# A change to a kernel

A Trainium2 kernel in raw Bass. Each change is traced through the code before it is run; then its result is given, and at the end why.

## The inputs

From the reference program:

~~~python
kernel_name = 'mk_gnn_preln_d4_gnn_r64_e9a030'
~~~

The reference program's inputs, by name, type and shape:

~~~text
x: float32 [100000, 128]
src: int32 [25000]
dst: int32 [25000]
edge_attr_128: float32 [25000, 128]
edge_attr_2: float32 [25000, 2]
L0_gnn_W_gea: float32 [128, 128]
L0_gnn_W_lin: float32 [128, 128]
L0_gnn_gamma: float32 [128]
L0_gnn_beta: float32 [128]
L1_gnn_W_lin: float32 [128, 128]
L1_gnn_att: float32 [4, 32]
L1_gnn_W_eb: float32 [4, 1]
L1_gnn_bias: float32 [128]
L1_gnn_W_res: float32 [128, 128]
L2_gnn_W: float32 [128, 384]
L3_gnn_W_l: float32 [128, 128]
L3_gnn_W_r: float32 [128, 128]
L3_gnn_b_l: float32 [128]
~~~

## The kernel

This version passes the check below. Parts that the changes do not touch are left out, as marked.

~~~python
import concourse.bass as bass
from concourse import mybir
from contextlib import ExitStack, contextmanager
f32 = mybir.dt.float32
bf16 = mybir.dt.bfloat16
i32 = mybir.dt.int32
ALU = mybir.AluOpType
ACT = mybir.ActivationFunctionType
AX = mybir.AxisListType
P = 125
J = 8
B = P * J
C = 128
H = 4
HC = C // H
# ... lines 16 to 19 left out
SLOPE = 0.2
NST = 4
NH = 3
START = 64
FIRST = 16
FAR = 1e30
# ... lines 26 to 63 left out
def gnn_program(nc, x, src_pt, dst_pt, run_last, run_last_before, run_end_before, dst_next_pt, src_row, dst_row, dst_prev_row,
                edge_attr, edge_attr2_pt, w_gea, w_lin0, w_lin0_t, gamma, beta, w_lin1, att, w_eb, bias1, w_res1,
                w_self2, w_fwd2, w_bwd2, w_l3, w_r3, b_l3, out):
    N, E = x.shape[0], edge_attr.shape[0]
    NB, EIT, T = N // B, E // B, E // P
    assert NB * B == N and EIT * B == E and NB == 4 * EIT
    CW = C + 1
    PE_, DV, AC, GP, SP_ = nc.tensor, nc.vector, nc.scalar, nc.gpsimd, nc.sync
    def dram(name, shape, dt=f32):
        return nc.dram_tensor(name, shape, dt, kind="Internal").ap()
    slot_of = dram("slot_of", [N, 1], i32)
# ... lines 75 to 78 left out
    apart_row = dram("apart_row", [1, E])
# ... lines 80 to 98 left out
        sem = nc.alloc_semaphore(name)
# ... lines 100 to 103 left out
    def sem_of(ctx, name):
        return ctx.enter_context(cleared_semaphore(name))
    def dma_sem(ctx, name):
        sem = sem_of(ctx, name)
# ... lines 108 to 111 left out
        for sem in primed:
# ... lines 113 to 117 left out
        for n, sem in enumerate(fresh):
# ... lines 119 to 125 left out
    def keep(name, shape, dt=f32):
        return top.enter_context(nc.sbuf_tensor(name, shape, dt))
# ... lines 128 to 138 left out
    src_i = keep("src_i", [P, T], i32)
    dst_i = keep("dst_i", [P, T], i32)
    R = J + 1
# ... lines 142 to 156 left out
    with ExitStack() as ctx:
        def tile(name, shape, dt=f32):
            return ctx.enter_context(nc.sbuf_tensor(name, shape, dt))
# ... lines 160 to 171 left out
        after, after_col = tile("after", [1, EIT + 1]), tile("after_col", [EIT, 1])
# ... lines 173 to 234 left out
            def step(ins):
                n[0] += 1
                ins.then_inc(dve, 1)
                v.wait_ge(dve, START + n[0])
# ... lines 239 to 289 left out
    def pipeline(eng, period, steps, count=EIT, tail=0):
        steps = sorted(((s // period, s % period, r, what) for s, r, what in steps), key=lambda t: t[1:3])
        first, last = min(t[0] for t in steps), max(t[0] for t in steps)
        def peeled(n):
            for back, _, _, what in steps:
                if 0 <= n - back < count:
                    what(eng, n - back)
        for n in range(first, last):
            peeled(n)
        end = max(last, count + first - tail)
        if end > last:
            with eng.Fori(last, end) as i:
                for back, _, _, what in steps:
                    what(eng, i - back if back else i)
        for n in range(end, count + last):
            peeled(n)
    class Stage:
        def __init__(self, ctx, tag, units, when=None, period=None, gram_bank=None, banks=4):
# ... lines 308 to 467 left out
    class Tick:
# ... lines 469 to 487 left out
        def place(self, stage, at, before=None, back=1):
# ... lines 489 to 516 left out
        def load(self, sp, i):
# ... lines 518 to 526 left out
        def moves(self, at={}):
            s = self.stage
            steps = [(s.when[self.k[0]] + 3 - s.period, 0, self.load)]
            last = at.get("store", (s.when[self.k[3]] + 3, 0))
            return steps + ([(*last, self.store)] if self.s_stored is not None else [])
    def wait_sw(pool, sem, value):
        pool.wait_ge(sem, value)
        pool.sem_inc(pool_passed, 1)
    def wait_sp(sp, sem, value):
        sp.wait_ge(sem, value)
        sp.sem_inc(sp_passed, 1)
    def gather(to, table, index):
        return GP.indirect_dma_start(out=to, out_offset=None, in_=table,
                                     in_offset=bass.IndirectOffsetOnAxis(ap=index, axis=0))
    def scatter(table, index, of, limit):
        return GP.indirect_dma_start(out=table, out_offset=bass.IndirectOffsetOnAxis(ap=index, axis=0), in_=of,
                                     in_offset=None, bounds_check=limit, oob_is_err=False)
# ... lines 544 to 547 left out
    def bcast_row(t, i, n):
        return t[:, bass.ds(i * B, B)].to_broadcast([n, B])
    class Chain:
        def __init__(self, sem, steps):
            self.sem, self.steps, self.n, self.i, self.eng = sem, steps, 0, None, None
        def start(self, eng, i):
            assert self.n in (0, self.steps), self.n
            self.eng, self.i, self.n = eng, i, 0
            return self.step
        def step(self, ins):
            self.n += 1
            assert self.n <= self.steps
            ins.then_inc(self.sem, 1)
            self.eng.wait_ge(self.sem, self.i * self.steps + (self.n + START))
        def passed(self, eng, i):
            eng.wait_ge(self.sem, i * self.steps + (self.steps + START))
    NAMED = HALF
    class Runs:
        def __init__(self, ctx, tag, V, width, drow, s_row, carry_bank, banks, stored=None):
# ... lines 567 to 585 left out
        def load(self, sp, i):
# ... lines 587 to 594 left out
        def take_rows(self, v, i):
# ... lines 596 to 599 left out
        def equalities(self, v, i):
# ... lines 601 to 650 left out
    with ExitStack() as ctx:
# ... lines 652 to 655 left out
        t_bank, c_bank = (ctx.enter_context(nc.psum_tensor("A_" + n, [128, 512], f32)) for n in ("T", "carry"))
# ... lines 657 to 667 left out
        st = Stage(ctx, "A", [uU, grams[0], uV, *grams[1:]], gram_bank=gram_bank, banks=3)
        pl = st.plan
        gate = tile("gate", [P, J, C])
        V = tile("V", [P, J, 2 * C])
        junk = tile("junk", [P, J, P])
        upper = tile("upper", [P, P])
        drow, srow = tile("drow", [P, B], i32), tile("srow", [P, B], i32)
# ... lines 675 to 684 left out
        src8, dst8 = tile("src8", [P, J], i32), tile("dst8", [P, J], i32)
        once8, slot8 = tile("once8", [P, NAMED], i32), tile("slot8", [P, NAMED], i32)
        s_upper, s_set = sem_of(ctx, "A_upper_set"), sem_of(ctx, "A_constants_set")
        s_gl, s_dr, s_sr = sem_of(ctx, "A_gate_loaded"), sem_of(ctx, "A_dst_row"), sem_of(ctx, "A_src_row")
# ... lines 689 to 692 left out
        runs = Runs(ctx, "A", V, 2 * C, drow, s_dr, c_bank[:, 0:2 * C], [t_bank], stored=s_eqst)
# ... lines 694 to 698 left out
        s_cols, s_map = sem_of(ctx, "A_source_columns"), dma_sem(ctx, "A_slot_named")
# ... lines 700 to 704 left out
        def _(pool):
# ... lines 706 to 727 left out
            def fetch_targets(pool, i):
                pool.wait_ge(s_v, FIRST + i * (16 * J))
                GP.tensor_copy(dst8[:, :], dst_i[:, bass.ds(i * J, J)]).then_inc(s_cols2, 1)
# ... lines 731 to 733 left out
                for j in range(J):
                    gather(xv[:, j, :], x[:, :], dst8[:, j:j + 1]).then_inc(s_v, 16)
# ... lines 736 to 738 left out
            pool.wait_ge(s_map, FIRST + 16 * NAMED * EIT)
        @block.sync
        def _(sp):
# ... lines 742 to 754 left out
            def load_targets(sp, i):
                wait_sp(sp, runs.s_eq, START + i)
                sp.dma_start(drow[:, :], bcast_row(dst_row, i, P)).then_inc(s_dr, 16)
            def load_sources(sp, i):
                wait_sp(sp, s_cnt, START + i)
                sp.dma_start(srow[:, :], bcast_row(src_row, i, P)).then_inc(s_sr, 16)
# ... lines 761 to 787 left out
        def _(v):
# ... lines 789 to 796 left out
            def repeats(v, i):
# ... lines 798 to 808 left out
                DV.scalar_tensor_tensor(out=once_i[:, bass.ds(i * J, J)], in0=again[:, bass.ds(i * J, J)],
                                        scalar=float(N), in1=s8[:, :], op0=ALU.mult, op1=ALU.add).then_inc(s_once, 1)
            def add_h(v, i, k, to, x_, s_stored):
                v.wait_ge(s_stored, START + i * 32)
                v.wait_ge(st.s_norm, START + i * (2 * pl.n) + 2 * k + 2)
                DV.tensor_tensor(to[:, :, :], x_[:, :, :], st.h[k % NH][:, :, 0:C], ALU.add).then_inc(st.s_xh, 1)
            def add_u(v, i):
                add_h(v, i, kU, a0b["S"], xu, s_sta["S"])
            def end_u(v, i):
                v.wait_ge(s_gate, START + i + 1)
                for half in range(2):
                    ps = st.part(v, i, kU, half, 1)
                    sl = slice(half * HALF, half * HALF + HALF)
                    DV.tensor_tensor(V[:, sl, C:2 * C], ps, V[:, sl, 0:C], ALU.mult).then_inc(st.s_done["D"], 1)
# ... lines 823 to 833 left out
            def finish(v, i):
# ... lines 835 to 841 left out
                DV.tensor_tensor(hh[:, :, :], agg[:, :, :], yb["D"][:, :, :], ALU.add).then_inc(s_ag, 1)
# ... lines 843 to 851 left out
        def _(a):
            a.wait_ge(s_set, START + 1)
            def gates(a, i):
                a.wait_ge(s_gl, START + i * 32 + 32)
                runs.used(a, i)
                AC.activation(V[:, :, 0:C], gate[:, :, :], ACT.Sigmoid).then_inc(s_gate, 1)
# ... lines 858 to 864 left out
            def squares(a, i):
# ... lines 866 to 868 left out
                AC.activation(sq_y[:, :, :], yb["D"][:, :, :], ACT.Square).then_inc(s_sq, 1)
            def keep_sums(g):
                def do(a, i):
# ... lines 872 to 877 left out
                    AC.activation(to[:, :, C:2 * C], bank[:, :, C:2 * C], ACT.Copy).then_inc(runs.s_total, 1)
# ... lines 879 to 901 left out
    with ExitStack() as ctx:
# ... lines 903 to 910 left out
        step_ = sem_of(ctx, "N_dve_step")
# ... lines 912 to 926 left out
        def _(a):
            a.wait_ge(step_, START + VAR_STEP)
            AC.activation(col[:, 5:6], col[:, 4:5], ACT.Sqrt, bias=col[:, 11:12]).then_inc(s_std, 1)
# ... lines 930 to 934 left out
        def _(v):
            n = [0]
            def step(ins):
                n[0] += 1
                ins.then_inc(step_, 1)
                v.wait_ge(step_, START + n[0])
# ... lines 941 to 972 left out
    with ExitStack() as ctx:
# ... lines 974 to 976 left out
        tick = Tick(x0, final, s_x0, None, 0)
        st = Stage(ctx, "W", tick.units, period=5)
# ... lines 979 to 993 left out
    with ExitStack() as ctx:
        tile = lambda n, s, d=f32: ctx.enter_context(nc.sbuf_tensor("B_" + n, s, d))
        sem = lambda n: sem_of(ctx, "B_" + n)
# ... lines 997 to 1007 left out
        bn_step = {k: Chain(sem("bn_step_" + k), 2) for k in "DS"}
# ... lines 1009 to 1011 left out
        s_cols, s_map = sem("source_columns"), dma_sem(ctx, "B_source_named")
        s_lcols, s_lmap = sem("lead_columns"), dma_sem(ctx, "B_lead_named")
        tick = Tick(x0, final, s_x0, s_fin, 3)
# ... lines 1015 to 1021 left out
        st = Stage(ctx, "B", [uS, t3, t2, t1, uT, t0, uD])
        kS, kT, kD = 0, 4, 6
        tick.place(st, (1, 2, 3, 5))
# ... lines 1025 to 1028 left out
        def _(pool):
            prime(pool)
            LATE = J - NAMED
            def name_sources(pool, i):
                pool.wait_ge(s_map, FIRST + i * (16 * LATE))
                GP.tensor_copy(lead8[:, 0:LATE], once_i[:, bass.ds(i * J + NAMED, LATE)]).then_inc(s_cols, 1)
                GP.tensor_copy(slot8[:, 0:LATE], slot_v[:, bass.ds(i * J + NAMED, LATE)]).then_inc(s_cols, 1)
                wait_sw(pool, s_cols, START + i * 2 + 2)
                for n in range(LATE):
                    wait_sw(pool, s_map, FIRST + i * (16 * LATE) + 16 * n)
                    scatter(slot_of[:, :], lead8[:, n:n + 1], slot8[:, n:n + 1], N - 1).then_inc(s_map, 16)
            pipeline(pool, 1, [(0, 0, name_sources)])
            pool.wait_ge(s_map, FIRST + 16 * LATE * EIT)
            def name_leads(pool, i):
                pool.wait_ge(s_lmap, FIRST + i * (16 * J))
                GP.tensor_copy(lead8[:, :], lead_i[:, bass.ds(i * J, J)]).then_inc(s_lcols, 1)
                GP.tensor_copy(slot8[:, :], slot_e[:, bass.ds(i * J, J)]).then_inc(s_lcols, 1)
                wait_sw(pool, s_lcols, START + i * 2 + 2)
                for j in range(J):
                    scatter(slot_of[:, :], lead8[:, j:j + 1], slot8[:, j:j + 1], N - 1).then_inc(s_lmap, 16)
            pipeline(pool, 1, [(0, 0, name_leads)])
            pool.wait_ge(s_lmap, FIRST + 16 * T)
        @block.sync
        def _(sp):
            def load(k, unit):
# ... lines 1054 to 1072 left out
            n = st.period
            pipeline(sp, n, tick.moves() + [(kS + 3 - n, 1, load("S", kS)), (kD + 3 - n, 1, load("D", kD)),
# ... lines 1075 to 1079 left out
        def _(v):
            def start(k):
                def do(v, i):
                    step = bn_step[k].start(v, i)
                    v.wait_ge(s_in[k], START + i * 64 + 64)
                    mul = bn_mul[:, :].unsqueeze(1).to_broadcast([P, J, C])
                    add = bn_add[:, :].unsqueeze(1).to_broadcast([P, J, C])
                    step(DV.tensor_tensor(yb[k][:, :, :], yb[k][:, :, :], mul, ALU.mult))
                    step(DV.tensor_tensor(yb[k][:, :, :], yb[k][:, :, :], add, ALU.add))
                    DV.scalar_tensor_tensor(out=a0b[k][:, :, :], in0=yb[k][:, :, :], scalar=0.0, in1=a0b[k][:, :, :],
                                            op0=ALU.max, op1=ALU.add).then_inc(s_x1[k], 1)
                return do
            def end(k, unit, to, s_stored):
                def do(v, i):
                    v.wait_ge(s_stored, START + i * 32)
                    for half in range(2):
                        ps = st.part(v, i, unit, half, 1)
                        DV.tensor_tensor(halves(to, half), ps, halves(a0b[k], half), ALU.add)\
                            .then_inc(st.s_done["D"], 1)
                return do
            pipeline(v, st.period, st.vector({kS: end("S", kS, x2s, s_xst), kD: end("D", kD, res, s_rst), **tick.ends()},
                                           {("end", 0): (3, 0.5), ("stats", 1): (0, 1.5), ("stats", 2): (2, 2.5),
                                            ("stats", 6): (6, 2.5)})
                     + [(kS - 1, 3, start("S")), (kD - 1, 3, start("D"))])
        @block.scalar
        def _(a):
            def proj(k, unit):
                def do(a, i):
                    a.wait_ge(s_pst[k], START + i * 32)
                    st.copy_part(a, i, unit, 0, pj[k])
                return do
            def second(a, i):
                for half in range(2):
                    for q in range(3):
                        if half == 0:
                            a.wait_ge(s_2st[q], START + i * 32)
                        bank = st.part(a, i, kT, half, q)
                        AC.activation(halves(part2[q], half), bank, ACT.Copy).then_inc(st.s_done["A"], 1)
            pipeline(a, st.period, st.scalar({kS: proj("S", kS), kD: proj("D", kD), kT: second}, {("std", 1): (1, 1.5)}))
        @block.tensor
        def _(pe):
            pipeline(pe, st.period, st.tensor())
    clear_semaphores()
    with ExitStack() as ctx:
        tile = lambda n, s, d=f32: ctx.enter_context(nc.sbuf_tensor("C_" + n, s, d))
        sem = lambda n: sem_of(ctx, "C_" + n)
        psum = lambda n, w=512: ctx.enter_context(nc.psum_tensor("C_" + n, [128, w], f32))
# ... lines 1127 to 1139 stand in the diff
        ones_h = tile("ones_h", [H, P])
        att_b, eb_b = tile("att_b", [P, C]), tile("eb_b", [P, H])
        lg, ls, ew, mf = (tile(n, [P, J, H]) for n in ("lg", "ls", "ew", "mf"))
        red8 = tile("red8", [P, J])
        JH = J * H
        arg, ex = tile("arg", [P, 3 * JH + H]), tile("ex", [P, 3 * JH + H])
        den, gd, ed = (tile(n, [P, J, H]) for n in ("den", "gd", "ed"))
        resb, x2b = tile("resb", [P, J, C]), tile("x2b", [P, J, C])
        part2 = [tile(f"part2{n}", [P, J, C]) for n in range(3)]
        src8, pu8 = tile("src8", [P, J], i32), tile("pu8", [P, J], i32)
        ss8, sd8 = tile("ss8", [P, J], i32), tile("sd8", [P, J], i32)
        t_bank, r_bank = psum("T"), psum("R")
        l_bank = psum("L")
# ... lines 1153 to 1164 stand in the diff
                  ready=lambda v, i: v.wait_ge(s_x2, START + i + 1))
        st = Stage(ctx, "C", tick.units + [uD], period=6, when=[0, 1, 2, 3, 5], banks=3)
# ... lines 1167 to 1223 stand in the diff
            def store_x2(sp, i):
                wait_sp(sp, s_x2, START + i + 1)
                split_load(sp, own(x2t["D"], i), x2b, s_xst)
            def store_parts(sp, i):
# ... lines 1228 to 1234 stand in the diff
        @block.vector
        def _(v):
            runs.clear()
            DV.memset(ones_h[:, :], 1.0)
            DV.memset(apart[:, B:B + 1], -FAR)
            DV.memset(f_last[:, :], -FAR).then_inc(s_set, 1)
            v.wait_ge(s_set, START + 1)
            v.wait_ge(s_con, START + 16)
            v.wait_ge(s_con2, START + 16)
            heads = lambda t: t.rearrange("p j (h c) -> p j h c", c=HC)
            spread = lambda t: t.unsqueeze(3).to_broadcast([P, J, H, HC])
            a_row = att_b[:, :].unsqueeze(1).to_broadcast([P, J, C])
            e_row = eb_b[:, :].unsqueeze(1).to_broadcast([P, J, H])
            part = lambda t, n: t[:, n * JH:(n + 1) * JH].rearrange("p (j h) -> p j h", h=H)
# ... lines 1249 to 1258 stand in the diff
                step(DV.tensor_tensor(z[:, :, :], z[:, :, :], a_row, ALU.mult))
                step(DV.tensor_reduce(lg[:, :, :], heads(z[:, :, :]), AX.X, ALU.add))
# ... lines 1261 to 1284 stand in the diff
                DV.tensor_copy(f_last[:, :], F[:, B - 1:B])
                DV.tensor_scalar(f_diag[:, :], ident[0:H, 0:H], f_diff[:, 0:1], None, ALU.mult).then_inc(s_G, 1)
            def exponents(v, i):
                step = ch["exponents"].start(v, i)
                v.wait_ge(s_lg, START + i + 1)
                v.wait_ge(s_ls, START + i + 1)
                v.wait_ge(s_R, START + i + 1)
                m = part(r_bank[0:P, :], 0)
                step(DV.tensor_tensor(mf[:, :, :], m, ls[:, :, :], ALU.max))
                DV.tensor_tensor(part(arg, 0), lg[:, :, :], m, ALU.subtract)
                DV.tensor_tensor(part(arg, 1), m, mf[:, :, :], ALU.subtract)
                DV.tensor_tensor(part(arg, 2), ls[:, :, :], mf[:, :, :], ALU.subtract)
                DV.tensor_scalar(arg[:, 3 * JH:], r_bank[0:P, JH:JH + H], 0.0, None, ALU.min).then_inc(s_arg, 1)
            def values(v, i):
                v.wait_ge(s_ex, START + i + 1)
                DV.tensor_tensor(heads(V[:, :, 0:C]), heads(pu[:, :, :]), spread(part(ex, 0)), ALU.mult)
                DV.tensor_copy(V[:, :, C:CH], part(ex, 0))
                f, kept = ex[0:R, 3 * JH:3 * JH + H], runs.kept
                DV.tensor_tensor(kept[:, C:CH], kept[:, C:CH], f, ALU.mult)
                before = kept[:, 0:C].rearrange("p (h c) -> p h c", c=HC)
                DV.tensor_tensor(before, before, f.unsqueeze(2).to_broadcast([R, H, HC]), ALU.mult).then_inc(s_V, 1)
            def finish(v, i):
                step = ch["finish"].start(v, i)
                g, es, total = part(ex, 1), part(ex, 2), runs.total[:, :, C:CH]
                runs.ready(v, i)
                step(DV.tensor_tensor(den[:, :, :], total, g, ALU.mult))
                step(DV.tensor_tensor(den[:, :, :], den[:, :, :], es, ALU.add))
                step(DV.tensor_scalar(den[:, :, :], den[:, :, :], 1e-12, None, ALU.max))
# ... lines 1313 to 1335 stand in the diff
                    AC.activation(lgT[:, n * (B // 2):(n + 1) * (B // 2)], l_bank[0:H, 0:B // 2], ACT.Copy)\
                        .then_inc(s_lgT, 1)
                return do
            def exponentials(a, i):
                a.wait_ge(s_arg, START + i + 1)
                AC.activation(ex[:, :], arg[:, :], ACT.Exp).then_inc(s_ex, 1)
            def second(a, i):
                for half in range(2):
                    for q in range(3):
                        if half == 0:
                            a.wait_ge(s_2st[q], START + i * 32)
                        bank = st.part(a, i, kD, half, q)
                        AC.activation(halves(part2[q], half), bank, ACT.Copy).then_inc(st.s_done["A"], 1)
            def keep_first(a, i):
                a.wait_ge(s_x2, START + i)
                runs.keep_sums(0)(a, i)
            pipeline(a, st.period, st.scalar(at={("turned", 2): (3, 3), ("turned", 3): (4, 4.5), ("turned", 4): (6, 2.5)})
                     + [(7, 2.5, second), (-2, 1.5, logit_rows(0)), (-2, 4, logit_rows(1)), (-2, 5, keep_pv), (1, 0.5, exponentials),
                        (2, 1.5, runs.keep_carry), (2, 4, keep_first),
                        (3, 1.5, runs.keep_sums(1)), (3, 4, runs.keep_sums(2))])
        @block.tensor
        def _(pe):
            pe.wait_ge(s_set, START + 1)
            def turn_logits(half):
                def do(pe, i):
                    pe.wait_ge(s_lg, START + i + 1)
                    pe.wait_ge(s_lgT, START + i * 2 + half)
                    for j in range(HALF):
                        ins = PE_.transpose(l_bank[0:H, j * P:(j + 1) * P], lg[:, half * HALF + j, :], ident[0:P, 0:P])
                    ins.then_inc(s_lT, 1)
                return do
            def turn_maxima(pe, i):
                pe.wait_ge(s_G, START + i + 1)
                pe.sem_inc(pe_passed, 1)
                for j in range(J):
                    PE_.transpose(r_bank[0:P, j * H:(j + 1) * H], G[:, j * P:(j + 1) * P], ident[0:H, 0:H])
                PE_.matmul(r_bank[0:P, JH:JH + H], ones_h[:, :], f_diag[:, :], start=True, stop=True).then_inc(s_R, 1)
            def carry(pe, i):
                pe.wait_ge(s_V, START + i + 1)
                runs.carry(pe, i)
            pipeline(pe, st.period, st.tensor({("turn", 1): (3, -0.5)})
                     + [(-2, -1, turn_logits(0)), (-2, 0.5, turn_logits(1)), (1, -0.5, turn_maxima), (2, -1, carry), (2, 2, runs.sums(0)),
                        (3, -0.25, runs.sums(1)), (3, 2, runs.sums(2))])
    clear_semaphores()
    with ExitStack() as ctx:
        tile = lambda n, s, d=f32: ctx.enter_context(nc.sbuf_tensor("D_" + n, s, d))
        sem = lambda n: sem_of(ctx, "D_" + n)
        psum = lambda n: ctx.enter_context(nc.psum_tensor("D_" + n, [128, 512], f32))
# ... lines 1384 to 1387 left out
        drow, srow = tile("drow", [P, B], i32), tile("srow", [P, B], i32)
        s8, rc8 = tile("s8", [P, J], i32), tile("rc8", [P, J])
        idx, apart = tile("idx", [P, T], i32), tile("apart", [P, T])
        idx_lo, idx_hi = tile("idx_lo", [P, HALF], i32), tile("idx_hi", [P, HALF], i32)
        from8, to8 = tile("from8", [P, J], i32), tile("to8", [P, J], i32)
        selfb, meanb, sumb = tile("selfb", [P, J, C]), tile("meanb", [P, J, C]), tile("sumb", [P, J, C])
        GROUPS = [range(0, 2), range(2, 5), range(5, 8)]
        t_bank, b_bank = psum("T"), [psum(f"B{n}") for n in range(len(GROUPS))]
# ... lines 1396 to 1399 left out
        s_dr, s_sr, s_sl, s_eq = sem("dst_row"), sem("src_row"), sem("self_loaded"), sem("equalities_ready")
        s_B, s_Bs = sem("back_in_psum"), sem("back_kept")
        runs = Runs(ctx, "D", fu, CW, drow, s_dr, b_bank[0][:, 2 * CW:3 * CW], [t_bank])
        s_idx, s_sum, s_sst = sem("back_index_step"), sem("self_plus_mean"), sem("stored_self")
        ticks = [Tick(x0[k], final[k], s_x0[k], s_fin[k], 3 + 2 * EIT + k, 2, f"_{k}") for k in range(2)]
        st = Stage(ctx, "D", ticks[0].units + ticks[1].units, when=[0, 1, 2, 3, 5, 6, 7, 8], period=10, banks=2)
# ... lines 1406 to 1408 left out
        ch = {n: Chain(sem("step_" + n), c) for n, c in (("source", 1), ("finish", 3))}
# ... lines 1410 to 1412 left out
        def _(pool):
            prime(pool)
            pool.wait_ge(s_set, START + 2)
            def add_back(pool, i, j, index):
                pool.wait_ge(s_add, i * (16 * J) + (16 * j + FIRST))
                pool.sem_inc(s_freed, 1)
                GP.indirect_dma_start(out=back[:, :], in_=bs[:, j, :], in_offset=None, compute_op=ALU.add,
                                      out_offset=bass.IndirectOffsetOnAxis(ap=index, axis=0)).then_inc(s_add, 16)
            def source_half(pool, i, fetches, adds):
                if fetches:
                    pool.wait_ge(s_fu, FIRST + i * (16 * J))
                    GP.tensor_copy(from8[:, :], slot_s[:, bass.ds(i * J, J)]).then_inc(s_from, 1)
                    wait_sw(pool, s_from, START + i + 1)
                    wait_sw(pool, runs.s_sum, START + i * runs.n)
                if adds:
                    GP.tensor_copy(idx_hi[:, :], idx[:, bass.ds(i * J + (HALF - 2 * J), HALF)]).then_inc(s_hi, 1)
                    wait_sw(pool, s_hi, i + (START - 1))
                for j in range(J):
                    if fetches:
                        gather(fu[:, j, 0:C], fwd2[:, :], from8[:, j:j + 1]).then_inc(s_fu, 16)
# ... lines 1433 to 1436 left out
            def target_half(pool, i, fetches, adds):
                if fetches:
                    pool.wait_ge(s_bv, FIRST + i * (16 * J))
                    GP.tensor_copy(to8[:, :], slot_d[:, bass.ds(i * J, J)]).then_inc(s_to, 1)
                    wait_sw(pool, s_to, START + i + 1)
                    wait_sw(pool, s_B, START + i * len(GROUPS))
                if adds:
                    GP.tensor_copy(idx_lo[:, :], idx[:, bass.ds(i * J - J, HALF)]).then_inc(s_lo, 1)
                    wait_sw(pool, s_lo, START + i)
                for j in range(J):
                    if fetches:
                        gather(bv[:, j, 0:C], bwd2[:, :], to8[:, j:j + 1]).then_inc(s_bv, 16)
# ... lines 1449 to 1455 left out
            with pool.Fori(2, EIT) as i:
# ... lines 1457 to 1461 left out
            pool.wait_ge(s_add, FIRST + 16 * T)
        @block.sync
        def _(sp):
            def load_indices(sp, i):
                wait_sp(sp, runs.s_eq, START + i)
                wait_sp(sp, s_eq, START + i)
                sp.dma_start(drow[:, :], bcast_row(dst_row, i, P)).then_inc(s_dr, 16)
                sp.dma_start(srow[:, :], bcast_row(src_row, i, P)).then_inc(s_sr, 16)
# ... lines 1470 to 1480 left out
        def _(v):
# ... lines 1482 to 1485 left out
            DV.tensor_tensor(apart[:, :], pads[:, 0:1].to_broadcast([P, T]), slot_s[:, :], ALU.subtract).then_inc(s_idx, 1)
            v.wait_ge(s_idx, START + 1)
            DV.tensor_tensor(apart[:, :], apart[:, :], again[:, :], ALU.mult).then_inc(s_idx, 1)
            v.wait_ge(s_idx, START + 2)
            DV.tensor_tensor(idx[:, :], apart[:, :], slot_s[:, :], ALU.add).then_inc(s_set, 1)
            def same_source(v, i):
# ... lines 1492 to 1495 left out
                DV.tensor_tensor(Q[:, :, :], by_tile(srow), to_rows(s8), ALU.is_equal).then_inc(s_eq, 1)
            def finish(v, i):
# ... lines 1498 to 1505 left out
                DV.tensor_tensor(sumb[:, :, :], meanb[:, :, :], selfb[:, :, :], ALU.add).then_inc(s_sum, 1)
# ... lines 1507 to 1526 left out
        def _(pe):
            pe.wait_ge(s_set, START + 1)
            def carry(pe, i):
                pe.wait_ge(s_fu, FIRST + i * (16 * J) + 16 * J)
                pe.wait_ge(s_Bs, i * len(GROUPS) + (1 - len(GROUPS) + START))
                runs.carry(pe, i)
            def backs(pe, i):
                pe.wait_ge(s_bv, FIRST + i * (16 * J) + 16 * J)
                pe.wait_ge(s_eq, START + i + 1)
# ... lines 1536 to 1543 left out
    with ExitStack() as ctx:
        tile = lambda n, s, d=f32: ctx.enter_context(nc.sbuf_tensor("E_" + n, s, d))
        sem = lambda n: sem_of(ctx, "E_" + n)
        x2b = {k: tile("x2" + k, [P, J, C]) for k in "DS"}
# ... lines 1548 to 1562 left out
        st = Stage(ctx, "E", units, when=[0, 2], period=4)
        kk = {"D": 0, "S": 1}
        pl = st.plan
        ch = {k: Chain(sem("dve_step_" + k), 4) for k in "DS"}
# ... lines 1567 to 1569 left out
        def _(pool):
            prime(pool)
            pool.wait_ge(s_idx, START + 2)
            def put(pool, i):
                pool.wait_ge(s_out, FIRST + i * (16 * J))
                GP.tensor_copy(put8[:, :], outs[:, bass.ds(i * J, J)]).then_inc(s_put, 1)
# ... lines 1576 to 1580 left out
            pool.wait_ge(s_out, FIRST + 16 * T)
        @block.sync
        def _(sp):
            def load(k, base):
# ... lines 1585 to 1603 left out
        def _(v):
            def start(k):
                def do(v, i):
                    step = ch[k].start(v, i)
                    v.wait_ge(s_in[k], START + i * 96 + 96)
                    step(DV.tensor_scalar(rc8[k][:, :], backb[k][:, :, C], 1.0, None, ALU.max))
                    step(DV.reciprocal(rc8[k][:, :], rc8[k][:, :]))
                    step(DV.tensor_tensor(backb[k][:, :, 0:C], backb[k][:, :, 0:C],
                                          rc8[k][:, :].unsqueeze(2).to_broadcast([P, J, C]), ALU.mult))
                    step(DV.tensor_tensor(selfb[k][:, :, :], selfb[k][:, :, :], backb[k][:, :, 0:C], ALU.add))
                    n = kk[k]
                    v.wait_ge(st.s_norm, i * (2 * pl.n) + (2 * n + 2 - 2 * pl.n + START))
                    v.wait_ge(st.s_done["D"], i * pl.by["D"] + pl.taken("D", n, 1, 1, back=1))
                    DV.scalar_tensor_tensor(out=x3b[k][:, :, :], in0=selfb[k][:, :, :], scalar=0.0, in1=x2b[k][:, :, :],
                                            op0=ALU.max, op1=ALU.add).then_inc(s_x3[k], 1)
                return do
            def end(k):
                def do(v, i):
# ... lines 1622 to 1624 left out
                    else:
                        v.wait_ge(s_out, FIRST + i * (16 * J))
# ... lines 1627 to 1631 left out
            DV.tensor_tensor(far[:, :], slot_s[:, :], slot_v[:, :], ALU.not_equal).then_inc(s_idx, 1)
            v.wait_ge(s_idx, START + 1)
            DV.scalar_tensor_tensor(out=outs[:, :], in0=far[:, :], scalar=float(N), in1=src_i[:, :],
                                    op0=ALU.mult, op1=ALU.add).then_inc(s_idx, 1)
# ... lines 1636 to 1647 left out
    with ExitStack() as ctx:
        tile = lambda n, s, d=f32: ctx.enter_context(nc.sbuf_tensor("F_" + n, s, d))
        sem = lambda n: sem_of(ctx, "F_" + n)
        pu = tile("pu", [P, J, CW])
        drow = tile("drow", [P, B], i32)
# ... lines 1653 to 1656 left out
        c_bank = ctx.enter_context(nc.psum_tensor("F_carry", [128, 512], f32))
        s_pu, s_out = dma_sem(ctx, "F_src_rows"), dma_sem(ctx, "F_rows_written")
        s_set, s_from, s_lead, s_dr, s_ld = (sem(n) for n in (
            "constants_set", "slots_copied", "leads_copied", "dst_row", "x4_D_loaded"))
        s_res = sem("rows_ready")
        runs = Runs(ctx, "F", pu, CW, drow, s_dr, c_bank[:, 0:CW], t_banks)
        ch = {n: Chain(sem("step_" + n), c) for n, c in (("finish", 3),)}
# ... lines 1664 to 1666 left out
        def _(pool):
            prime(pool)
            pool.wait_ge(s_set, START + 1)
            def fetch(pool, i):
                runs.used(pool, i)
                pool.wait_ge(s_pu, FIRST + i * (16 * J))
                GP.tensor_copy(from8[:, :], slot_s[:, bass.ds(i * J, J)]).then_inc(s_from, 1)
                wait_sw(pool, s_from, START + i + 1)
                for j in range(J):
                    gather(pu[:, j, 0:C], proj3[:, :], from8[:, j:j + 1]).then_inc(s_pu, 16)
            def put(pool, i):
                pool.wait_ge(s_out, FIRST + i * (16 * J))
                GP.tensor_copy(lead8[:, :], lead_i[:, bass.ds(i * J, J)]).then_inc(s_lead, 1)
# ... lines 1680 to 1684 left out
            pool.wait_ge(s_out, FIRST + 16 * T)
        @block.sync
        def _(sp):
            with sp.Fori(0, EIT) as i:
                wait_sp(sp, runs.s_eq, START + i)
                sp.dma_start(drow[:, :], bcast_row(dst_row, i, P)).then_inc(s_dr, 16)
# ... lines 1691 to 1693 left out
        def _(v):
            runs.clear()
            DV.memset(pu[:, :, C:CW], 1.0).then_inc(s_set, 1)
            v.wait_ge(s_set, START + 1)
            def finish(v, i):
# ... lines 1699 to 1705 left out
                v.wait_ge(s_out, FIRST + i * (16 * J))
                DV.tensor_tensor(outb[:, :, :], meanb[:, :, :], x4d[:, :, :], ALU.add).then_inc(s_res, 1)
# ... lines 1708 to 1716 left out
        def _(pe):
            pe.wait_ge(s_set, START + 1)
            def add_up(pe, i):
                pe.wait_ge(s_pu, FIRST + i * (16 * J) + 16 * J)
# ... lines 1721 to 1745 left out
    before = np.concatenate([none, ends[:-1, J - 1]])[None, :]
# ... lines 1747 to 1765 left out
~~~

## The check

Each version is built for the chip and then run in the instruction-level simulator with its race detector on. The run must end, and the outputs must be finite and agree with the reference within bounds. A version can fail by a data race, a semaphore race, a deadlock, NaN or inf, wrong values, a read of memory that it has not written, or a refusal by the build. The simulator fills memory that was never written with NaN and refuses most reads of bytes that still belong to an earlier tile.

## Change 1, to the kernel above

~~~diff
--- before.py
+++ after.py
@@ -1127,13 +1127,11 @@
         x0, final = tile("x0", [P, J, C]), tile("final", [P, J, C])
         s_x0, s_fin = sem("x_block"), sem("out_stored")
         pu, pv = tile("pu", [P, J, C]), tile("pv", [P, J, C])
-        pv_kept = tile("pv_kept", [P, J, C])
-        z, mixed = tile("z", [P, J, C]), tile("mixed", [P, J, C])
+        pv_kept = tile("pv_kept", [P, 2 * J, C])
+        z, zs, zf, mixed = (tile(n, [P, J, C]) for n in ("z", "zs", "zf", "mixed"))
         CH = C + H
         V = tile("V", [P, J, CH])
-        drow = tile("drow", [P, B], i32)
-        drow4, dprev = tile("drow4", [H, B], i32), tile("dprev", [H, B], i32)
-        s_seg, s_dr4 = sem("segments_ready"), sem("segment_rows")
+        s_apart = sem("boundaries_loaded")
         apart = tile("apart", [H, B + 1])
         lgT, F, G = tile("lgT", [H, B]), tile("F", [H, B]), tile("G", [H, B])
         f_last, f_diff, f_diag = tile("f_last", [H, 1]), tile("f_diff", [H, 1]), tile("f_diag", [H, H])
@@ -1153,12 +1151,12 @@
         s_con, s_con2, s_set = sem("att_loaded"), sem("eb_loaded"), sem("constants_set")
         s_pu, s_pv, s_slots = (dma_sem(ctx, "C_" + n) for n in ("src_rows", "dst_rows", "slots_fetched"))
         s_cols, s_src, s_tgt = sem("slots_copied"), sem("sources_copied"), sem("targets_copied")
-        s_dr, s_rl = sem("index_rows"), sem("res_loaded")
+        s_dr, s_rl = sem("equalities_loaded"), sem("res_loaded")
         s_lg, s_ls, s_kept = sem("logits_ready"), sem("self_logits_ready"), sem("pv_kept")
         s_lT, s_lgT, s_G, s_R = sem("logits_turned"), sem("logits_row_ready"), sem("maximum_ready"), sem("maximum_turned")
         s_arg, s_ex, s_V = sem("exponents_ready"), sem("exp_ready"), sem("values_ready")
         s_x2 = sem("x2_ready")
-        runs = Runs(ctx, "C", V, CH, drow, s_dr, r_bank[:, 64:64 + CH], [t_bank])
+        runs = Runs(ctx, "C", V, CH, None, s_dr, r_bank[:, 64:64 + CH], [t_bank])
         s_xst, s_2st = sem("stored_x2"), [sem(f"stored_part2{n}") for n in range(3)]
         tick = Tick(x0, final, s_x0, s_fin, 3 + EIT)
         uD = Unit("D2", x2b, [("self2", None, "A"), ("fwd2", None, "A"), ("bwd2", None, "A")],
@@ -1167,57 +1165,48 @@
         kD = 4
         tick.place(st, range(4))
         pl = st.plan
-        ch = {n: Chain(sem("step_" + n), c) for n, c in (("logits", 4), ("self", 3), ("segments", 1), ("maxima", 3),
+        ch = {n: Chain(sem("step_" + n), c) for n, c in (("logits", 4), ("self", 3), ("maxima", 3),
                                                          ("exponents", 1), ("finish", 7))}
         start_semaphores()
         block = ctx.enter_context(nc.Block())
+        def kept_rows(i):
+            return pv_kept[:, bass.ds((i % 2) * J, J), :]
         @block.gpsimd
         def _(pool):
             prime(pool)
-            def find_slots(j):
-                gather(ss8[:, j:j + 1], slot_of[:, :], src8[:, j:j + 1]).then_inc(s_slots, 16)
-            def fetch(i, more):
+            def target_rows(pool, i):
                 pool.wait_ge(s_pv, FIRST + i * (16 * J))
                 GP.tensor_copy(sd8[:, :], slot_d[:, bass.ds(i * J, J)]).then_inc(s_tgt, 1)
                 pool.wait_ge(s_kept, START + i)
-                pool.wait_ge(s_lg, START + i)
                 wait_sw(pool, s_tgt, START + i + 1)
                 for j in range(J):
                     gather(pv[:, j, :], proj1[:, :], sd8[:, j:j + 1]).then_inc(s_pv, 16)
+            def take_slots(pool, i):
                 pool.wait_ge(s_slots, FIRST + i * (16 * J) + 16 * J)
                 pool.wait_ge(s_pu, FIRST + i * (16 * J))
-                if more:
-                    GP.tensor_copy(src8[:, :], src_i[:, bass.ds(i * J + J, J)]).then_inc(s_src, 1)
                 GP.tensor_copy(pu8[:, :], ss8[:, :]).then_inc(s_cols, 1)
                 GP.tensor_copy(slot_s[:, bass.ds(i * J, J)], ss8[:, :]).then_inc(s_cols, 1)
-                if more:
-                    pool.wait_ge(s_src, START + i + 2)
-                wait_sw(pool, s_cols, START + i * 2 + 2)
-                if more:
-                    for j in range(J):
-                        find_slots(j)
+            def find_slots(pool, i):
+                pool.wait_ge(s_slots, FIRST + i * (16 * J))
+                GP.tensor_copy(src8[:, :], src_i[:, bass.ds(i * J, J)]).then_inc(s_src, 1)
+                pool.wait_ge(s_cols, START + i * 2)
+                wait_sw(pool, s_src, START + i + 1)
+                for j in range(J):
+                    gather(ss8[:, j:j + 1], slot_of[:, :], src8[:, j:j + 1]).then_inc(s_slots, 16)
+            def source_rows(pool, i):
+                pool.wait_ge(s_cols, START + i * 2 + 2)
                 wait_sw(pool, s_V, START + i)
                 for j in range(J):
                     gather(pu[:, j, :], proj1[:, :], pu8[:, j:j + 1]).then_inc(s_pu, 16)
-            GP.tensor_copy(src8[:, :], src_i[:, 0:J]).then_inc(s_src, 1)
-            wait_sw(pool, s_src, START + 1)
-            for j in range(J):
-                find_slots(j)
-            with pool.Fori(0, EIT - 1) as i:
-                fetch(i, True)
-            fetch(EIT - 1, False)
+            pipeline(pool, 1, [(0, 0, target_rows), (0, 0.1, take_slots), (-1, 0.2, find_slots), (0, 0.3, source_rows)])
             pool.wait_ge(s_cols, START + 2 * EIT)
         @block.sync
         def _(sp):
             sp.dma_start(att_b[:, :], att.to_broadcast([P, C])).then_inc(s_con, 16)
             sp.dma_start(eb_b[:, :], w_eb.to_broadcast([P, H])).then_inc(s_con2, 16)
-            def load_targets(sp, i):
-                wait_sp(sp, runs.s_eq, START + i)
-                sp.dma_start(drow[:, :], bcast_row(dst_row, i, P)).then_inc(s_dr, 16)
-            def load_segments(sp, i):
-                wait_sp(sp, s_seg, START + i)
-                sp.dma_start(drow4[:, :], bcast_row(dst_row, i, H)).then_inc(s_dr4, 16)
-                sp.dma_start(dprev[:, :], bcast_row(dst_prev_row, i, H)).then_inc(s_dr4, 16)
+            def load_boundaries(sp, i):
+                wait_sp(sp, s_G, START + i)
+                sp.dma_start(apart[:, 0:B], bcast_row(apart_row, i, H)).then_inc(s_apart, 16)
             def load_res(sp, i):
                 wait_sp(sp, s_x2, START + i)
                 split_load(sp, resb, own(res1, i), s_rl)
@@ -1228,7 +1217,7 @@
                 for q, to in enumerate((own(self2["D"], i), rows(fwd2, i), rows(bwd2, i))):
                     wait_sp(sp, st.s_done["A"], i * pl.by["A"] + pl.taken("A", kD, 1, q))
                     split_load(sp, to, part2[q], s_2st[q])
-            pipeline(sp, st.period, tick.moves() + [(1 - 6, 1, load_targets), (-7, 1, load_segments), (-1, 1.5, load_res), (1, 1.5, store_x2),
+            pipeline(sp, st.period, tick.moves() + [(1 - 6, 1, runs.load), (-7, 1, load_boundaries), (-1, 1.5, load_res), (1, 1.5, store_x2),
                                                     (8, 3, store_parts)])
             for s_ in (s_fin, s_xst, *s_2st):
                 sp.wait_ge(s_, START + 32 * EIT)
@@ -1249,10 +1238,9 @@
             def logits(v, i):
                 step = ch["logits"].start(v, i)
                 v.wait_ge(s_ls, START + i + 1)
-                v.wait_ge(s_pv, FIRST + i * (16 * J) + 16 * J)
                 v.wait_ge(s_pu, FIRST + i * (16 * J) + 16 * J)
                 DV.tensor_copy(red8[:, :], reduced[:, bass.ds(i * J, J)])
-                step(DV.tensor_tensor(z[:, :, :], pu[:, :, :], pv[:, :, :], ALU.add))
+                step(DV.tensor_tensor(z[:, :, :], pu[:, :, :], kept_rows(i), ALU.add))
                 step(DV.scalar_tensor_tensor(out=z[:, :, :], in0=z[:, :, :], scalar=SLOPE, in1=z[:, :, :],
                                              op0=ALU.mult, op1=ALU.max))
                 DV.tensor_tensor(ew[:, :, :], red8[:, :].unsqueeze(2).to_broadcast([P, J, H]), e_row, ALU.mult)
@@ -1261,24 +1249,18 @@
                 DV.tensor_tensor(lg[:, :, :], lg[:, :, :], ew[:, :, :], ALU.add).then_inc(s_lg, 1)
             def self_logits(v, i):
                 step = ch["self"].start(v, i)
-                v.wait_ge(s_pv, FIRST + i * (16 * J) + 16 * J)
+                v.wait_ge(s_kept, START + i + 1)
                 v.wait_ge(s_arg, START + i)
-                v.wait_ge(s_lg, START + i)
-                step(DV.scalar_tensor_tensor(out=z[:, :, :], in0=pv[:, :, :], scalar=SLOPE, in1=pv[:, :, :],
+                step(DV.scalar_tensor_tensor(out=zs[:, :, :], in0=kept_rows(i), scalar=SLOPE, in1=kept_rows(i),
                                              op0=ALU.mult, op1=ALU.max))
-                step(DV.tensor_tensor(z[:, :, :], z[:, :, :], a_row, ALU.mult))
-                step(DV.tensor_reduce(ls[:, :, :], heads(z[:, :, :]), AX.X, ALU.add))
+                step(DV.tensor_tensor(zs[:, :, :], zs[:, :, :], a_row, ALU.mult))
+                step(DV.tensor_reduce(ls[:, :, :], heads(zs[:, :, :]), AX.X, ALU.add))
                 DV.scalar_tensor_tensor(out=ls[:, :, :], in0=ls[:, :, :], scalar=2.0, in1=e_row,
                                         op0=ALU.mult, op1=ALU.add).then_inc(s_ls, 1)
-            def segments(v, i):
-                step = ch["segments"].start(v, i)
-                v.wait_ge(s_dr4, START + i * 32 + 32)
-                step(DV.tensor_tensor(apart[:, 0:B], drow4[:, :], dprev[:, :], ALU.not_equal))
-                DV.tensor_scalar(apart[:, 0:B], apart[:, 0:B], -FAR, None, ALU.mult).then_inc(s_seg, 1)
-                v.wait_ge(s_seg, START + i + 1)
             def maxima(v, i):
                 step = ch["maxima"].start(v, i)
                 v.wait_ge(s_lgT, START + i * 2 + 2)
+                v.wait_ge(s_apart, START + i * 16 + 16)
                 step(DV.tensor_tensor_scan(F[:, :], apart[:, 0:B], lgT[:, :], f_last[:, 0:1], ALU.add, ALU.max))
                 step(DV.tensor_tensor_scan(G[:, ::-1], apart[:, B:0:-1], F[:, ::-1], -FAR, ALU.add, ALU.max))
                 step(DV.tensor_tensor(f_diff[:, :], f_last[:, :], G[:, 0:1], ALU.subtract))
@@ -1313,23 +1295,22 @@
                 step(DV.reciprocal(den[:, :, :], den[:, :, :]))
                 DV.tensor_tensor(gd[:, :, :], den[:, :, :], g, ALU.mult)
                 step(DV.tensor_tensor(ed[:, :, :], den[:, :, :], es, ALU.mult))
-                v.wait_ge(s_kept, START + i + 1)
                 DV.tensor_tensor(heads(mixed[:, :, :]), heads(runs.total[:, :, 0:C]), spread(gd[:, :, :]), ALU.mult)
-                step(DV.tensor_tensor(heads(z[:, :, :]), heads(pv_kept[:, :, :]), spread(ed[:, :, :]), ALU.mult))
+                step(DV.tensor_tensor(heads(zf[:, :, :]), heads(kept_rows(i)), spread(ed[:, :, :]), ALU.mult))
                 v.wait_ge(s_rl, START + i * 32 + 32)
-                step(DV.tensor_tensor(z[:, :, :], z[:, :, :], resb[:, :, :], ALU.add))
+                step(DV.tensor_tensor(zf[:, :, :], zf[:, :, :], resb[:, :, :], ALU.add))
                 v.wait_ge(s_xst, START + i * 32)
                 v.wait_ge(st.s_norm, i * (2 * pl.n) + (2 * kD + 2 - 2 * pl.n + START))
-                DV.tensor_tensor(x2b[:, :, :], mixed[:, :, :], z[:, :, :], ALU.add).then_inc(s_x2, 1)
+                DV.tensor_tensor(x2b[:, :, :], mixed[:, :, :], zf[:, :, :], ALU.add).then_inc(s_x2, 1)
             pipeline(v, st.period, st.vector(tick.ends(), {("stats", 2): (2, -0.5), ("end", 2): (4, 3.5), ("coef", 3): (3, 2.5), ("end", 3): (6, 0.5)})
-                     + [(-4, 3, self_logits), (-3, 3, logits), (-1, 3, segments), (-1, 4, maxima), (0, 3, exponents),
-                        (1, 3, values), (1, 4, runs.equalities), (4, 3, finish)])
+                     + [(-4, 3, self_logits), (-3, 3, logits), (-1, 4, maxima), (0, 3, exponents),
+                        (1, 3, values), (1, 4, runs.take_rows), (4, 3, finish)])
         @block.scalar
         def _(a):
             def keep_pv(a, i):
                 a.wait_ge(s_pv, FIRST + i * (16 * J) + 16 * J)
-                a.wait_ge(s_x2, START + i)
-                AC.activation(pv_kept[:, :, :], pv[:, :, :], ACT.Copy).then_inc(s_kept, 1)
+                a.wait_ge(s_x2, i + (START - 1))
+                AC.activation(kept_rows(i), pv[:, :, :], ACT.Copy).then_inc(s_kept, 1)
             def logit_rows(n):
                 def do(a, i):
                     a.wait_ge(s_lT, START + i * 2 + n + 1)
~~~

### Trace

1. The diff, hunk by hunk.
- Tiles: `pv_kept` becomes `[P, 2 * J, C]`. `zs` and `zf` are added. `drow`, `drow4`, `dprev`, `s_seg` and `s_dr4` go, and `s_apart` arrives.
- Runs: `s_dr` is renamed and `Runs` takes `None` for `drow`.
- Chains: "segments" leaves `ch`.
- Pool: `kept_rows(i)` is defined. `find_slots`/`fetch` are replaced by four functions under `pipeline(pool, 1, ...)`.
- SP: `load_targets` and `load_segments` are replaced by `runs.load` and `load_boundaries`, which loads `apart_row` into `apart[:, 0:B]`.
- Vector: `logits`, `self_logits` and `finish` read `kept_rows(i)`. `segments` goes, `maxima` waits on `s_apart`, and `runs.take_rows` replaces `runs.equalities`.
- Scalar: `keep_pv` waits on `s_x2` one block earlier and writes `kept_rows(i)`. The scalar `pipeline` list lies outside the diff.

2. Space. `pv_kept` adds 4096 bytes per partition, and `zs` and `zf` add 8192. The three removed rows were 1000 × 4 = 4000 bytes each, 12000 in all. Over these named tiles the net growth is 288 bytes, and the total cannot be formed from the printed lines.

3. Can a half of `pv_kept` be overwritten too early? `keep_pv(i)` waits `s_x2 >= i + 63`.
- i=0 needs 63 and i=1 needs 64, both met at the start.
- i=2 needs 65, which is `finish(0)`.
- `finish(0)` raises `s_x2` after its `zf` product, whose `step` waited. `self_logits(0)` and `logits(0)` stand earlier, with stepped reads.

Half 0 is therefore free when block 2 writes it.

4. Can `pv` be overwritten too early? Its only remaining reader is `keep_pv`. `target_rows(i)` has `pool.wait_ge(s_kept, START + i)`, so the copy of block i-1 is complete. The removed `s_lg` wait guarded `logits`' read of `pv`, which is gone.

5. Pool loop. `find_slots` has back -1, so n=-1 runs `find_slots(0)`: `s_slots >= 16`, `s_cols >= 64`. At n=0:
- `target_rows(0)` passes with `s_kept >= 64`.
- `take_slots(0)` waits 16+128=144 on `s_slots`, then raises `s_cols` to 66.
- `find_slots(1)` waits `s_cols >= 66` and `s_slots >= 144`.
- `source_rows(0)` waits `s_V >= 64`.

In a middle trip `source_rows(i)` waits for `values(i-1)`. The last trip omits `find_slots` through the `0 <= n - back < count` test. Writing `src8` after `s_slots` reached full count is safe, since the gathers that read it are finished.

6. `apart`. `load_boundaries(i)` waits `s_G >= START + i`, so `maxima(i-1)` has finished. `maxima(i)` waits START + 16i + 16 on `s_apart`. The memset of column B is disjoint from `apart[:, 0:B]`. The code that fills `apart_row` and the bodies of `runs.load` and `take_rows` are left out.

7. Who writes `kept_rows(i)` before `self_logits(i)` reads it? `v.wait_ge(s_kept, START + i + 1)` names `keep_pv(i)`. Previously this function waited only for the gather on `s_pv`, so `keep_pv` could come late. Does its place on the scalar queue still suit? The list reads `(-2, 1.5, logit_rows(0)), (-2, 4, logit_rows(1)), (-2, 5, keep_pv)`.

8. Expand with period 6. -2 gives back = -2 // 6 = -1 and position 4 for all three. `sorted(..., key=lambda t: t[1:3])` orders by (position, r): (4, 1.5), (4, 4), (4, 5). In the peeled trip n=-1 each receives block 0, so the scalar stream has `logit_rows(0)` of block 0, then `logit_rows(1)` of block 0, then `keep_pv(0)`. Each wait is issued on that in-order stream, so `keep_pv(0)` cannot start before `logit_rows(0)` has passed its own wait.

9. Follow that wait for i=0.
- `a.wait_ge(s_lT, START + i * 2 + n + 1)` needs `s_lT >= 65`.
- `s_lT` is raised by `turn_logits(0)` on the tensor queue, which waits `s_lg >= START + 1 = 65`.
- `s_lg` is raised at the end of `logits(0)` on Vector, which waits `s_ls >= 65`.
- `s_ls` is raised at the end of `self_logits(0)`, which now waits `s_kept >= 65`.
- `s_kept` goes from 64 to 65 only in `keep_pv(0)`, behind `logit_rows(0)` and `logit_rows(1)`.

The cycle is scalar → tensor → vector → scalar.

10. Can any other increment break it? In the printed section, `s_kept` is raised only in `keep_pv`, `s_ls` only in `self_logits`, `s_lg` only in `logits`, and `s_lT` only in `turn_logits`. The hidden start-up lines must leave them at START for the block-0 waits to mean anything: were `s_kept` already 65, the wait before the first `pv` copy would guard nothing. Each engine runs its own stream and meets the others only through semaphores, as the Trainium skill's architecture overview says, so no engine can step past its wait.

11. Does the old order show the same cycle? There `self_logits(0)` needed only `s_pv >= 144`, and `s_kept` was first needed by `finish(0)` at (4, 3) and by the next `pv` gather. `keep_pv` after the logit rows was harmless then. The new read moves the need ahead without moving the producer.

12. Remaining places. `zs` is written by stepped operations of `self_logits` alone, and `zf` by `finish` alone, so splitting `z` adds no shared bytes. The new Vector reads are SBUF tensors of equal shape. `kept_rows` needs a dynamic offset `(i % 2) * J`; how the builder lowers the remainder is not printed.

13. Weighing. The cycle of steps 8 and 9 closes on block 0 under every schedule. No race was found on the printed lines, and a refusal over `i % 2` or `None` has no printed support. The forecast is a hang: Scalar stuck on `s_lT`, Tensor on `s_lg`, Vector on `s_kept`.

Verdict before the run: it deadlocks (chance of passing: 3 in 100).

### Result

The version deadlocked.

~~~text
DeadlockException: Deadlock detected!
simulate(): machine quiescent with 7 timeline(s) still parked — deadlock:
  Core 0: ACT waits for PE, PE waits for DVE, DVE waits for ACT.
  The program has branches, so an instruction said to be still to come may never run.
  Core 0: ACT is stuck at I-6653 (Activation, kernel.py:1317): C_logits_turned (Sem120) is 64 and must be >= 65. PE I-7155 (Matmult, kernel.py:1345) would add 1, but comes 4 instructions after I-7151, where PE is stuck; 5 more instructions would add to it.
  Core 0: PE is stuck at I-7151 (EventSemaphore, just before kernel.py:1345): C_logits_ready (Sem117) is 64 and must be >= 65. DVE I-5922 (TensorTensor, kernel.py:1249) would add 1, but comes 12 instructions after I-5902, where DVE is stuck; 2 more instructions would add to it.
  Core 0: DVE is stuck at I-5902 (EventSemaphore, just before kernel.py:1254): C_pv_kept (Sem119) is 64 and must be >= 65. ACT I-6658 (Activation, kernel.py:1313) would add 1, but comes 3 instructions after I-6653, where ACT is stuck; 2 more instructions would add to it.
  Core 0: PL is stuck at I-5444 (RegisterAlu, just before kernel.py:539): C_pv_kept (Sem119) is 64 and must be >= 65. ACT I-6658 (Activation, kernel.py:1313) would add 1, but comes 3 instructions after I-6653, where ACT is stuck; 2 more instructions would add to it.
  ... the rest is left out
~~~

## Trying a fix

Step 9 found this cycle: ACT waits for `C_logits_turned` 65, PE for `C_logits_ready` 65, DVE for `C_pv_kept` 65, each at 64. PL waits for that last count too. `keep_pv` must precede both `logit_rows` calls on ACT.

~~~diff
--- before.py
+++ after.py
@@ -1332,5 +1332,5 @@
                 runs.keep_sums(0)(a, i)
             pipeline(a, st.period, st.scalar(at={("turned", 2): (3, 3), ("turned", 3): (4, 4.5), ("turned", 4): (6, 2.5)})
-                     + [(7, 2.5, second), (-2, 1.5, logit_rows(0)), (-2, 4, logit_rows(1)), (-2, 5, keep_pv), (1, 0.5, exponentials),
+                     + [(7, 2.5, second), (-2, 1.5, logit_rows(0)), (-2, 4, logit_rows(1)), (-5, 5, keep_pv), (1, 0.5, exponentials),
                         (2, 1.5, runs.keep_carry), (2, 4, keep_first),
                         (3, 1.5, runs.keep_sums(1)), (3, 4, runs.keep_sums(2))])
~~~

`(-5, 5)` keeps back -1 but moves `keep_pv` to position 1, ahead of `self_logits` at position 2 and both logit rows. For block i it needs `finish(i-2)` and gathers behind `values(i-2)`, both from earlier trips, so no new cycle shows. Counts and space stay unchanged. The main risk is what the deadlock hid: left-out `runs.load`, `take_rows`, the boundary data, or a total that the first run never tested numerically. Chance of passing: 84 in 100.

The patched version passed the check.

The pass confirms that moving `keep_pv` cures the circle and that the left-out lines named in the forecast held, though the patched version was not run on a chip. No wait is weakened. An overlap is given up: in trip `i`, `keep_pv(i+1)` makes ACT wait from position 1 for its `pv` gathers, and `runs.keep_carry` now stands behind that wait. The printed lines show no other place to mend.

## Why change 1 failed

The rule comes from the code and the message: an engine's stream stops at its wait, so a copy must stand ahead of every wait on its own engine that depends, through other engines, on that copy's reader. Before the change, `self_logits` read `pv` itself and needed no copy. The Trainium skill's page on hangs lists an unsatisfiable set of semaphore waits as a cause, so a chip would hang too (not run).

The trace in hindsight. The forecast was right; steps 7 to 9 decided it. Step 7's "waited only for the gather on `s_pv`" is too strong: the old `self_logits` also waited on `s_arg` and `s_lg` at `START + i`. Those two are met at the start for block 0, so step 11's statement about `self_logits(0)` stands.

Step 10 has a false aside: "the wait before the first `pv` copy would guard nothing". That copy, `keep_pv(0)`, waits on `s_pv` and `s_x2`. An initial 65 on `s_kept` would instead empty the waits of `target_rows(1)` and `self_logits(0)`. The message's 64 settles the starting value, which the step had only inferred, since the start-up lines are left out.

Step 12's doubt about `(i % 2) * J`, and step 13's about `None`, are settled: the failing version was built and simulated, and the patched version passes with both. Recounted, the 288 bytes over the named tiles, 144 and 66 hold.

To carry over. When a consumer gains a wait on another engine's result, such as a copy of a buffer that it used to read itself, find the instruction that makes the result in its engine's expanded pipeline order and check that nothing ahead of it there waits, through other engines, on that same block's consumer.
